# A change to a kernel

A Trainium2 kernel in raw Bass. Each change is traced through the code before it is run; then its result is given, and at the end why.

## The inputs

From the reference program:

~~~python
kernel_name = 'mk_decoder_preln_d2_seqx_r8_f8f5ca'
~~~

The reference program's inputs, by name, type and shape:

~~~text
x: float32 [8, 256, 256]
ctx_2048: float32 [8, 64, 256]
mask_BxS2_ff1: float32 [8, 64]
mask_BxS2_bk0: bool [8, 64]
L0_attn_w_qkv: float32 [256, 6144]
L0_attn_w_o: float32 [2048, 256]
L0_xattn_Wq: float32 [256, 256]
L0_xattn_bq: float32 [256]
L0_xattn_Wk: float32 [256, 256]
L0_xattn_bk: float32 [256]
L0_xattn_Wv: float32 [256, 256]
L0_xattn_bv: float32 [256]
L0_xattn_Wqf: float32 [64, 16]
L0_xattn_Wkf: float32 [64, 16]
L0_xattn_Wo: float32 [256, 256]
L0_xattn_bo: float32 [256]
L0_ffn_weight1: bfloat16 [704, 256]
L0_ffn_weight2: bfloat16 [704, 256]
L0_ffn_weight3: bfloat16 [256, 704]
L1_xattn_norm_w: float32 [256]
L1_xattn_wq: float32 [256, 256]
L1_xattn_wk: float32 [256, 256]
L1_xattn_wv: float32 [256, 256]
L1_xattn_wo: float32 [256, 256]
L1_xattn_wg: float32 [256, 256]
L1_ffn_c_fc: float32 [256, 1024]
L1_ffn_c_proj: float32 [256, 1024]
~~~

## The kernel

This version passes the check below. Parts that the changes do not touch are left out, as marked.

~~~python
from contextlib import ExitStack
import numpy as np
import concourse.bass as bass
from concourse import mybir
F32 = mybir.dt.float32
F16 = mybir.dt.float16
BF16 = mybir.dt.bfloat16
I32 = mybir.dt.int32
ALU = mybir.AluOpType
ACT = mybir.ActivationFunctionType
AX = mybir.AxisListType
RMAX = bass.bass_isa.ReduceOp.max
RADD = bass.bass_isa.ReduceOp.add
P = 128
B, S, D = 8, 256, 256
KT = D // P
ST = S // P
NT = B * ST
H, DH = 16, 128
M = 64
XH, XD = 16, 16
# ... lines 22 to 28 left out
SPLIT_TOP = 64.0
# ... lines 30 to 34 left out
STREAMS = 4
# ... lines 36 to 55 left out
def attention_part(nc, g, block):
    ctx = ExitStack()
    sb = lambda n, s, d=F32: ctx.enter_context(nc.sbuf_tensor(n, s, d))
    sem = g.sem
# ... lines 60 to 66 left out
    BLK = 64
# ... lines 68 to 70 left out
    QB = D // BLK
    FULL = FF // P
# ... lines 73 to 76 left out
    CHUNK = -(-BLOCKS // ROUNDS)
# ... lines 78 to 106 left out
    ctxt = sb("ctx_t", [P, KT, B * M])
# ... lines 108 to 111 left out
    bdk = sb("feature_k", [P, XH // KT * FD])
# ... lines 113 to 115 left out
    k0t = sb("k0_t", [P, KT, B * M])
    vaug = sb("v_aug", [P, NP, 2, XH, XD + 1])
    maski = sb("mask_words", [P, B * M], I32)
# ... lines 119 to 129 left out
    kv_parts = [[t[:, :, 0:XD] for t in kv_heads], [t[:, :, XD:XD + 1] for t in kv_heads]]
# ... lines 131 to 151 left out
    part = [sb("nf4_part0", [P, CHUNK * BLK], BF16), sb("nf4_part1", [P, CHUNK * BLK], BF16)]
# ... lines 153 to 155 left out
    bank = [g.PS[:, b, :] for b in range(8)]
    half2 = lambda ap: ap.rearrange("p (t n) -> p t n", t=2)
    qk_ps = bank[0:2]
    sc_ps = [half2(b) for b in bank[2:4]]
    sc_both = g.PS[:, 2:4, :].rearrange("p b (t n) -> p (b t) n", t=ST)
    xm_ps = [half2(b) for b in bank[4:6]]
    m_ps = bank[6]
# ... lines 163 to 168 stand in the diff
    mv_ready = sem("mv_ready")
    veps_ready = sem("veps_ready")
    rstd_ready = sem("rstd_ready")
    xn_ready = sem("xn_ready")
    xnt_full = sem("xnt_full")
    xnh_ready = sem("xnh_ready")
    xnl_ready = sem("xnl_ready")
# ... lines 176 to 182 left out
    whi_ready = sem("whi_ready")
    wlo_ready = sem("wlo_ready")
# ... lines 185 to 267 left out
    def _(sp):
# ... lines 269 to 312 left out
        def by_column(t, flat):
            places = []
            for n in range(2):
                at = n * FULL * QB
# ... lines 317 to 320 left out
            at = (2 * FULL + 1) * QB
            places.append((t[:, at:at + KT * R3].rearrange("p (k j) -> p k j", k=KT),
# ... lines 323 to 368 left out
    def _(pool):
# ... lines 370 to 387 left out
        def kept_bias(a):
            rows = slice(a * M, (a + 1) * M)
            own = vaug[rows, :, a, :, 0:XD]
            shape = [M, NP, XH, XD]
            nc.gpsimd.tensor_tensor(own, bv0[rows, :].rearrange("p (h e) -> p h e", e=XD).unsqueeze(1).broadcast_to(shape),
                                    keep0[rows, :].unsqueeze(2).unsqueeze(3).broadcast_to(shape),
                                    ALU.mult).then_inc(bias_kept, 1)
            pool.wait_ge(bias_kept, 2 * a + 1)
            nc.gpsimd.tensor_copy(vaug[rows, :, a, :, XD:XD + 1],
                                  keep0[rows, :].unsqueeze(2).unsqueeze(3).broadcast_to([M, NP, XH, 1])).then_inc(
# ... lines 398 to 400 left out
        nc.gpsimd.memset(g.v1[:, :, :, :, :], 0.0).then_inc(cleared, 1)
        pool.wait_ge(second_loads, 48)
        pool.wait_ge(cleared, 3)
        kept_bias(0)
        rstd_of(1)
        pool.wait_ge(rstd_ready, 2)
        kept_bias(1)
# ... lines 408 to 413 stand in the diff
        def step(i, c, h, nth, r):
            st, s1_ = Step(i, c), Step(i, c - 1)
            un = (st.u + 1) % 2
            for a in range(2):
                if preps(i, c, 2 + a):
                    pool.wait_ge(whi_ready, h * 2 + (3 + a))
                    weights_lo(un, a)
# ... lines 421 to 438 left out
    def _(act):
        def split_hi(u, h, a):
            for s in (2 * a, 2 * a + 1):
                last = nc.scalar.activation(wst[:, u, s, :], wst[:, u, s, :], ACT.Copy, scale=wsc[:, u, s:s + 1])
            last.then_inc(wscaled, 1)
            act.wait_ge(wscaled, h * 2 + (1 + a))
            nc.scalar.activation(whi[:, u, 2 * a:2 * a + 2], wst[:, u, 2 * a:2 * a + 2], ACT.Copy).then_inc(whi_ready, 1)
        def value_out_hi(u):
            nc.scalar.activation(mhi[:, u].rearrange("p k d -> p (k d)"), m_ps, ACT.Copy,
                                 scale=1.0 / SPLIT_TOP).then_inc(mhi_ready, 1)
        def token_half(t):
            act.wait_ge(xnt_full, t + 1)
            nc.scalar.activation(xnh[:, :, t * P:(t + 1) * P],
                                 qk_ps[t % 2][:, 0:KT * P].rearrange("p (k n) -> p k n", k=KT),
                                 ACT.Copy).then_inc(xnh_ready, 1)
# ... lines 454 to 465 left out
        for m in range(KT):
            act.wait_ge(k1_full, m + 1)
            nc.scalar.activation(g.k1t[:, m, :], bank[6 + m], ACT.Copy, scale=float(XD) ** -0.5).then_inc(k1_ready, 1)
        def key_values(q):
            act.wait_ge(kv_full, q + 1)
            for a in range(2):
                rows, cols = slice(a * FD, (a + 1) * FD), slice(a * (XD + 1), (a + 1) * (XD + 1))
                for b in range(2):
                    for e in range(2):
                        last = nc.scalar.activation(
                            g.kv0[rows, 2 * q + b, 4 * e:4 * e + 4, cols],
                            bank[4 + e][rows, 0:4 * 2 * 34].rearrange("p (j b c) -> p j b c", j=4, b=2)[:, :, b, cols],
                            ACT.Copy)
# ... lines 479 to 482 left out
        def score_rows(i, par):
            for s in range(2):
                act.wait_ge(qk_full, i * 2 + s + 1)
                nc.scalar.activation(qk[:, par, s, :], qk_ps[s], ACT.Copy).then_inc(qk_ready, 1)
        for t in range(NT - 2):
# ... lines 488 to 497 left out
            if t % 4 == 1:
                q = t // 4
                act.wait_ge(v1_full, q + 1)
                for a in range(2):
                    rows = slice(a * M, (a + 1) * M)
# ... lines 503 to 513 left out
        def step(i, c, h, nth, r):
# ... lines 515 to 528 left out
            if runs(i, 1):
# ... lines 530 to 533 left out
                nc.scalar.activation(nbias[:, :], nmax[:, :], ACT.Copy, bias=float(np.log(EXP_TOP)),
                                     scale=unscale[:, s1_.u, 0:1]).then_inc(nbias_ready, 1)
# ... lines 536 to 547 left out
            if known(i) and i == KV_HI:
                act.wait_ge(lin_step, 9)
                for n, (kv, hi, _) in enumerate(kv_parts):
                    nc.scalar.activation(hi, kv, ACT.Copy, scale=g.lin_scale[:, 1 + n:2 + n]).then_inc(kv_halves, 1)
            for n in range(2):
                if known(i) and i == ROUNDING[n]:
                    act.wait_ge(tern, 2)
                    nc.scalar.activation(tf[n], tf[n], ACT.Copy, bias=ROUND, scale=trec[:, n:n + 1]).then_inc(tround, 1)
# ... lines 556 to 565 left out
        def gated_weights(w):
            act.wait_ge(wt_full, w + 1)
            nc.scalar.activation(g.w12t[:, w // KT, w % KT, :], bank[w % 2].bitcast(BF16)[:, 0:FF],
                                 ACT.Copy).then_inc(wt_ready, 1)
# ... lines 570 to 579 left out
    def _(dve):
        def statistics(p):
            tiles = range(TP * p, TP * (p + 1))
            dve.wait_ge(x_loaded[p], 16)
            for t in tiles:
                nc.vector.bn_stats(stats[:, t, :], g.X[:, t, :]).then_inc(stats_ready, 1)
# ... lines 586 to 589 left out
            nc.vector.tensor_scalar(rstd[:, TP * p:TP * (p + 1)], mv[:, TP * p:TP * (p + 1), 1], LN_EPS, None,
                                    ALU.add).then_inc(veps_ready, 1)
# ... lines 592 to 594 left out
        def scales(u, h):
# ... lines 596 to 601 left out
            nc.vector.reciprocal(wsc[:, u, :], amall[:, u, :]).then_inc(recip_ready, 1)
# ... lines 603 to 615 left out
        def context_values(p):
# ... lines 617 to 619 left out
            for a in range(2):
                rows = slice(a * M, (a + 1) * M)
                own = vaug[rows, p, a, :, 0:XD]
                nc.vector.scalar_tensor_tensor(out=own, in0=bank[4 + p // 2][rows, p % 2 * D:(p % 2 + 1) * D]
                                               .rearrange("p (h e) -> p h e", e=XD), scalar=keep0[rows, p:p + 1], in1=own,
                                               op0=ALU.mult, op1=ALU.add).then_inc(vaug_ready, 1)
# ... lines 626 to 647 left out
        def block_sums():
            dve.wait_ge(s1_in, 16)
            nc.vector.tensor_reduce(srow[:, :], s1[:, :, :], AX.X, ALU.add).then_inc(nsum_ready, 1)
            nc.vector.tensor_reduce(smax[0:RB, :], s1[:, 0:2, :], AX.X, ALU.max).then_inc(nsum_ready, 1)
# ... lines 652 to 667 left out
        for t in range(NT):
# ... lines 669 to 679 left out
            if t == NT - 1:
                dve.wait_ge(cleared, 2)
                dve.wait_ge(block_max_ready, 3)
                nc.vector.reciprocal(divide[:, 0:BLOCKS], s1t[:, :]).then_inc(divide_ready, 1)
# ... lines 684 to 712 left out
        def level_part(r, k):
            cols = table[:, bass.ds(r * (CHUNK * BLK), CHUNK * BLK)]
            by_block = lambda ap: ap.rearrange("p (b w) -> p b w", w=BLK)
            scale = lambda t: t[:, bass.ds(r * CHUNK, CHUNK)].unsqueeze(2).broadcast_to([P, CHUNK, BLK])
# ... lines 717 to 719 left out
            if k == 0:
                nc.vector.tensor_tensor(by_block(cols), by_block(cols), scale(divide), ALU.mult).then_inc(lv, 1)
# ... lines 722 to 734 left out
            else:
# ... lines 736 to 740 left out
                nc.vector.tensor_tensor(pos[:, :], pos[:, :], neg[:, :], ALU.add).then_inc(lv, 1)
                done(3)
                nc.vector.tensor_tensor(by_block(cols), by_block(pos[:, :]), scale(repeat), ALU.mult).then_inc(lv, 1)
        def first_statistics(p):
            tiles = range(TP * p, TP * (p + 1))
            dve.wait_ge(x_added, STEPS - NP + p + 1)
            for t in tiles:
                nc.vector.bn_stats(stats[:, t, :], g.X[:, t, :]).then_inc(early_stats, 1)
# ... lines 749 to 752 left out
            nc.vector.tensor_scalar(rstd[:, TP * p:TP * (p + 1)], mv[:, TP * p:TP * (p + 1), 1], LN_EPS, None,
                                    ALU.add).then_inc(early_eps, 1)
# ... lines 755 to 760 left out
        def linear_scales():
# ... lines 762 to 768 left out
            nc.vector.scalar_tensor_tensor(out=top(0, 1), in0=top(0, 1), scalar=float(D), in1=top(2, 3), op0=ALU.mult,
                                           op1=ALU.add).then_inc(lin_step, 1)
# ... lines 771 to 774 left out
            nc.vector.reciprocal(lin_rec[:, :], top(2, 5)).then_inc(lin_step, 1)
# ... lines 776 to 783 left out
        def step(i, c, h, nth, r):
            st, s1_, s2 = Step(i, c), Step(i, c - 1), Step(i, c - 2)
            un = (st.u + 1) % 2
            if runs(i, 2):
                dve.wait_ge(exp_ready, i - 1)
                nc.vector.reciprocal(rrow[:, s2.par, :], rowsum[:, s2.par, :]).then_inc(rrh_ready, 1)
                with nc.allow_low_precision("the half that the other half corrects"):
                    nc.vector.reciprocal(rhl[:, s2.par, :, 0], rowsum[:, s2.par, :]).then_inc(rrh_ready, 1)
# ... lines 792 to 803 left out
            if runs(i, 1):
                dve.wait_ge(sc_full, i)
                nc.vector.tensor_reduce(nmax[:, :], sc_both, AX.X, ALU.max, negate=True).then_inc(nmax_ready, 1)
# ... lines 807 to 818 left out
            if runs(i, 2):
# ... lines 820 to 824 left out
                nc.vector.scalar_tensor_tensor(out=csum[:, :], in0=halves[:, :, 0], scalar=unscale[:, s2.u, 1:2],
                                               in1=csraw[:, :], op0=ALU.mult, op1=ALU.add).then_inc(csum_ready, 1)
# ... lines 827 to 871 left out
            if i == TERNARY:
                dve.wait_ge(tsum_in, 16)
                nc.vector.tensor_reduce(tall[:, :], trows[:, :, :].rearrange("p q s -> p s q"), AX.X,
                                        ALU.add).then_inc(tall_ready, 1)
# ... lines 876 to 879 left out
                nc.vector.reciprocal(trec[:, :], g.tscale[:, :]).then_inc(tern, 1)
                nc.vector.tensor_scalar(g.tscale255[:, :], g.tscale[:, 1:2], 1.0 / 255.0, None, ALU.mult)
                dve.wait_ge(mask_loaded, 16)
                nc.vector.tensor_copy(g.maskf[:, :, :], maski[:, :].rearrange("p (b m) -> p b m", m=M)).then_inc(mask_ready, 1)
                dve.wait_ge(mask_ready, 1)
                nc.vector.tensor_reduce(g.anykey[:, :], g.maskf[:, :, :], AX.X, ALU.max).then_inc(mask_ready, 1)
# ... lines 886 to 893 left out
                nc.vector.reciprocal(sprod[:, :], g.unhidden[:, :]).then_inc(hidden, 1)
# ... lines 895 to 899 left out
    def _(pe):
# ... lines 901 to 1005 left out
        def step(i, c, h, nth, r):
# ... lines 1007 to 1018 left out
            if runs(i, 2):
# ... lines 1020 to 1038 left out
                for b in range(2):
                    for t in range(ST):
                        at = (b * ST + t) * 2
# ... lines 1042 to 1068 left out
        def gated_weights(w):
# ... lines 1070 to 1075 left out
            for m in range(FULL):
                at = n * FULL * D + m * D + k * P
                nc.tensor.transpose(bank[w % 2].bitcast(BF16)[:, m * P:(m + 1) * P], table[:, at:at + P], g.identb[:, :])
# ... lines 1079 to 1082 left out
        for q in range(2):
            pe.wait_ge(wt_ready, 3 + q)
            for k in range(3 * q, 3 * q + 3):
                rows = min(P, FF - k * P)
                for n in range(KT):
                    at = k % 3 * D + n * P
                    src = table[:, W3 + n * FF + k * P:W3 + n * FF + k * P + rows]
                    last = nc.tensor.transpose(bank[q].bitcast(BF16)[0:rows, at:at + P], src, g.identb[:, :])
            last.then_inc(wt_full, 1)
    ctx.close()
def streams_part(nc, g, block):
    ctx = ExitStack()
    R = range(B)
    shared_by = lambda made: [made[b % STREAMS] for b in R]
    sb = lambda n, sh, d=F32: shared_by([ctx.enter_context(nc.sbuf_tensor(f"{n}_{s}", sh, d)) for s in range(STREAMS)])
    sem = g.sem
    HK = XH // KT
    xs = [g.X[:, ST * b:ST * (b + 1), :] for b in R]
    xn = sb("xn_stream", [P, ST, D])
    xt = sb("xt_stream", [P, KT, S])
    lin_xt = [g.first_xt[b] if b < STREAMS else xt[b] for b in R]
    ot = sb("ot_stream", [P, KT, S])
# ... lines 1105 to 1111 left out
    den = sb("den_stream", [P, ST, XH])
    shift = sb("shift_stream", [P, ST])
    small = sb("small_stream", [P, 16])
    PA = [g.PS[:, 2 * (b % STREAMS), :] for b in R]
    PB = [g.PS[:, 2 * (b % STREAMS) + 1, :] for b in R]
    both = [g.PS[:, 2 * (b % STREAMS):2 * (b % STREAMS) + 2, :] for b in R]
    tiles = lambda ap: ap.rearrange("p (t n) -> p t n", t=2)
    row_tiles = [slice(P // 2 * r, P // 2 * (r + 1)) for r in range(2)]
    xh = [xt[s][:, 0, :].bitcast(F16).rearrange("p (k n) -> p k n", k=KT) for s in R]
    xl = [xt[s][:, 1, :].bitcast(F16).rearrange("p (k n) -> p k n", k=KT) for s in R]
# ... lines 1122 to 1126 left out
    hl = lambda s, m: flat16(ot[s])[:, m] if m < 4 else flat16(qt[s])[:, m - 4]
# ... lines 1128 to 1131 left out
    pt = [mid[s][:, :] for s in R]
# ... lines 1133 to 1146 left out
    lin_o_full, lin_den, lin_rden, lin_o = (sem(f"lin_{k}") for k in ("o_full", "den", "rden", "o"))
    lin_ot_full, lin_ot, lin_out = (sem(f"lin_{k}") for k in ("ot_full", "ot", "out"))
    ffn_hi = sem("ffn_xt_hi")
    ffn_ab, ffn_tanh, ffn_u, ffn_h, ffn_hh, ffn_hl = (
        stream_sems(f"ffn_{k}") for k in ("ab", "tanh", "u", "h", "h_hi", "h_lo"))
    ffn_out = sem("ffn_out")
    fat_e_full, fat_max, fat_exp, fat_rsum, fat_p = (sem(f"fat_{k}") for k in ("e_full", "max", "exp", "rsum", "p"))
# ... lines 1154 to 1161 stand in the diff
    twot = lambda k: [sem(f"ter_{k}{t}") for t in range(ST)]
    ter_h_full, ter_relu, ter_sq, ter_max, ter_scale = (twot(k) for k in ("h_full", "relu", "sq", "max", "scale"))
    ter_n, ter_nt_full, ter_nt, ter_out = (twot(k) for k in ("n", "nt_full", "nt", "out"))
    ter_first_added = sem("ter_first_added")
    stored = sem("stored")
    NORM = ["stats", "aggr", "eps", "sh", "xn", "lo"]
    ROWS_BY_SCALAR = ("mem", "ter")
    row_shift = {k: sem(f"{k}_row_shift") for k in ROWS_BY_SCALAR}
    def norm_work(layer, after, more):
        return [f"{layer}_stats DVE .66 {after}", f"{layer}_aggr DVE .16", f"{layer}_eps DVE .08", f"{layer}_pow POOL .67",
                *([f"{layer}_sh DVE .12", f"{layer}_xn ACT .98"] if layer in ROWS_BY_SCALAR else [f"{layer}_xn DVE .65"]),
                f"{layer}_turn PE .47"] + [f"{layer}_{w}" for w in more]
    work = norm_work("lin", "", ["bias POOL 1.25 lin_xn", "xt ACT .49 lin_turn"])
    work += ["lin_q PE 1.83", "lin_qt ACT .74", "lin_f0 PE 1.0", "lin_h0 ACT .5 lin_f0", "lin_h1 ACT .5",
             "lin_l0 DVE .61 lin_h0", "lin_l1 DVE .61 lin_h1", "lin_f1 PE 1.0", "lin_h2 ACT .5", "lin_h3 ACT .5",
             "lin_l2 DVE .61 lin_h2", "lin_l3 DVE .61 lin_h3", "lin_o PE 1.5", "lin_den DVE .17", "lin_rden DVE .27",
             "lin_on DVE .75", "lin_ot PE .47", "lin_ote ACT .49", "lin_out PE 1.83", "lin_add DVE .6 lin_out lin_bias"]
    work += norm_work("ffn", "lin_add", ["xt ACT .49", "lo DVE .6"])
    for place in range(2 * FFT + 3):
        for back, part in enumerate(("ab PE .87", "tanh ACT .29", "u DVE .33", "h DVE .39", "hi ACT .32", "lo POOL .64")):
# ... lines 1182 to 1186 left out
                work += [f"ffn_{name}{m} {length} {after}"]
    work += [f"ffn_out PE 3.03 ffn_lo{FFT - 1}", "ffn_add DVE .67"]
    work += norm_work("fat", "ffn_add", ["xt ACT .49", "e PE 1.74 fat_xn"])
    work += ["fat_max DVE .61", "fat_exp ACT .9", "fat_rsum DVE .08", "fat_p DVE .52", "fat_pt PE .45 fat_p fat_xt",
             "fat_pte ACT .49", "fat_out PE 1.83", "fat_add DVE .6"]
    work += norm_work("mem", "fat_add", ["xt ACT .74"])
# ... lines 1193 to 1200 stand in the diff
        work += [f"ter{t}_{w}" for w in ("h PE 1.74" + (" ter0_nte ter0_add" if t else ""), "max DVE 1.13", "m0 DVE .12",
                                         f"relu ACT 1.0 ter{t}_max", f"c0 DVE .24 ter{t}_m0", "c1 DVE .08",
                                         f"sq ACT 1.04 ter{t}_relu ter{t}_c1", "n DVE .6", "nt PE .45", "nte ACT .91",
                                         "out PE .9", "add DVE .4")]
    turns = turns_by_engine(work)
    def in_turns(eng, stage):
# ... lines 1207 to 1213 left out
    by_head = lambda s: prob[s].rearrange("p (h m) -> p h m", m=M)
    norms = {"lin": lin, "ffn": ffn, "fat": fat, "mem": mem, "ter": ter}
    tile_of = lambda layer: int(layer[3:])
# ... lines 1217 to 1223 left out
    def _(pool):
        def stage(s, name, layer, part):
            if part == "pow":
                ln = norms[layer]
                pool.wait_ge(ln["veps"], nth_norm(layer, s))
                nc.gpsimd.tensor_tensor(rstd[s][:, :], rstd[s][:, :], g.neg_half[:, 0:ST], ALU.pow).then_inc(
                    ln["rstd"], 1)
            elif layer == "ffn":
                m = int(part[2:])
                rows = min(P, FF - m * P)
# ... lines 1234 to 1244 stand in the diff
                nc.gpsimd.tensor_tensor(xs[s][:, :, :], xs[s][:, :, :], g.bo0[:, :, :], ALU.add).then_inc(
                    bias_added, 1)
        in_turns("POOL", stage)
    @block.scalar
    def _(act):
        def stage(s, name, layer, part):
            if part == "xn":
                act.wait_ge(row_shift[layer], n[s])
                for t in range(ST):
                    last = nc.scalar.activation(xn[s][:, t, :], xs[s][:, t, :], ACT.Identity, bias=shift[s][:, t:t + 1],
                                                scale=rstd[s][:, t:t + 1])
                last.then_inc(norms[layer]["xn"], 1)
            elif part == "xt":
                ln = norms[layer]
                act.wait_ge(ln["xt_full"], nth_norm(layer, s))
                if layer in ("lin", "fat"):
                    nc.scalar.activation(xt[s][:, :, :], tiles(PA[s]), ACT.Copy).then_inc(ln["xt_ready"], 1)
                elif layer == "mem":
                    for k in range(KT):
                        last = nc.scalar.activation(xt[s][:, k, :], tiles(PA[s])[:, k, :], ACT.Copy,
                                                    scale=g.normw[:, k:k + 1])
                    last.then_inc(mem["xt_ready"], 1)
                else:
                    nc.scalar.activation(xh[s], tiles(PA[s]), ACT.Copy).then_inc(ffn_hi if layer == "ffn" else ter_hi, 1)
            elif name == "lin_qt":
                act.wait_ge(lin_q_full, n[s])
                for m in range(KT):
                    last = nc.scalar.activation(qt[s][:, m, :], tiles(PB[s])[:, m, :], ACT.Identity,
                                                bias=g.bq_scaled[:, m:m + 1], scale=g.lin_scale[:, 0:1])
                last.then_inc(lin_q, 1)
            elif layer == "lin" and part.startswith("h"):
                j = int(part[1:])
                act.wait_ge(lin_f_full[j // 2], n[s])
                nc.scalar.activation(qh[s][:, 2 * j:2 * j + 2, :], tiles((PA, PB)[j % 2][s]), ACT.Relu).then_inc(lin_fh[j], 1)
            elif name == "lin_ote":
                act.wait_ge(lin_ot_full, n[s])
                nc.scalar.activation(ot[s][:, :, :], tiles(PA[s]), ACT.Copy).then_inc(lin_ot, 1)
            elif layer == "ffn" and part.startswith("tanh"):
# ... lines 1283 to 1285 left out
                nc.scalar.activation(ht[s][0:rows, m, :], (PB, PA)[m % 2][s][0:rows, 0:S], ACT.Tanh,
                                     scale=0.5).then_inc(ffn_tanh[s], 1)
            elif layer == "ffn" and part.startswith("hi"):
# ... lines 1289 to 1291 left out
                nc.scalar.activation(hh[s][0:rows, m, :], ht[s][0:rows, m, :], ACT.Copy).then_inc(ffn_hh[s], 1)
# ... lines 1293 to 1298 left out
            elif name == "fat_pte":
                act.wait_ge(fat_pt_full, n[s])
                nc.scalar.activation(attt[s], tiles(PA[s]), ACT.Copy).then_inc(fat_pt, 1)
            elif name == "mem_qt":
                act.wait_ge(mem_q_full, n[s])
                nc.scalar.activation(qt[s][:, :, :], tiles(PB[s]), ACT.Copy).then_inc(mem_q, 1)
            elif name == "mem_ge":
                act.wait_ge(mem_g_full, n[s])
                nc.scalar.activation(gate[s][:, :, :], tiles(PA[s]), ACT.Tanh, scale=0.5).then_inc(mem_g, 1)
            elif part == "exp":
                t = tile_of(layer)
                act.wait_ge(mem_sub[t], n[s])
                nc.scalar.activation(prob[s], prob[s], ACT.Exp).then_inc(mem_exp[t], 1)
            elif part == "pte":
                t = tile_of(layer)
# ... lines 1314 to 1324 stand in the diff
                nc.scalar.activation(hid[s], both[s].rearrange("p b n -> p (b n)"), ACT.Relu,
                                     scale=g.tscale[:, 0:1]).then_inc(ter_relu[t], 1)
            elif part == "sq":
                t = tile_of(layer)
                act.wait_ge(ter_relu[t], n[s])
                act.wait_ge(ter_scale[t], n[s])
                nc.scalar.activation(hid[s], hid[s], ACT.Square, scale=small[s][:, 7:8]).then_inc(ter_sq[t], 1)
            elif part == "nte":
                t = tile_of(layer)
                act.wait_ge(ter_nt_full[t], n[s])
                nc.scalar.activation(numt[s], PA[s].bitcast(F16), ACT.Copy).then_inc(ter_nt[t], 1)
        in_turns("ACT", stage)
    @block.vector
    def _(dve):
        heads = lambda ap: ap.rearrange("p (h e) -> p h e", e=XD)
        spread = lambda ap: ap.unsqueeze(2).broadcast_to([P, XH, XD])
        scores = lambda s: both[s].rearrange("p b (h m) -> p (b h) m", m=M)
        with_sums = lambda bank: bank[:, 0:XH * (XD + 1)].rearrange("p (h c) -> p h c", c=XD + 1)
        nc.vector.tensor_tensor(g.mask4[:, :], g.headmask[:, 0:4], g.headmask[:, 4:8], ALU.add).then_inc(mask4_ready, 1)
        dve.wait_ge(mask4_ready, 1)
        before = {"ffn": lin["added"], "fat": ffn["added"], "mem": fat["added"], "ter": mem["added"]}
        def norm_stage(s, layer, part):
# ... lines 1347 to 1359 left out
            elif part == "eps":
                dve.wait_ge(norm_step[s], s // STREAMS * 2 * len(norms) + 2 * nth)
                if layer == "mem":
                    nc.vector.tensor_scalar(rstd[s][:, :], mv[s][:, :, 1], 1.0 + 1e-6, LN_EPS * 1e-6, ALU.mult,
                                            ALU.add).then_inc(ln["veps"], 1)
                else:
                    nc.vector.tensor_scalar(rstd[s][:, :], mv[s][:, :, 1], LN_EPS, None, ALU.add).then_inc(
# ... lines 1367 to 1377 left out
            elif part == "lo" and layer in ("ffn", "ter"):
                dve.wait_ge(ffn_hi if layer == "ffn" else ter_hi, n[s])
                nc.vector.tensor_tensor(xl[s], tiles(PA[s]), xh[s], ALU.subtract).then_inc(ln["xt_ready"], 1)
        def add_bank(s, full, bank, layer):
            dve.wait_ge(full, n[s])
            nc.vector.tensor_tensor(xs[s][:, :, :], xs[s][:, :, :], tiles(bank[s]), ALU.add).then_inc(
                norms[layer]["added"], 1)
        def stage(s, name, layer, part):
            if part in NORM:
                norm_stage(s, layer, part)
            elif layer == "lin" and part[0] == "l" and part != "lo":
                j = int(part[1:])
                dve.wait_ge(lin_fh[j], n[s])
                nc.vector.scalar_tensor_tensor(out=ql[s][:, 2 * j:2 * j + 2, :], in0=tiles((PA, PB)[j % 2][s]), scalar=0.0,
                                               in1=qh[s][:, 2 * j:2 * j + 2, :], op0=ALU.max,
                                               op1=ALU.subtract).then_inc(lin_f[j], 1)
            elif name == "lin_den":
                dve.wait_ge(lin_o_full, n[s])
                for t, bank in enumerate((PA[s], PB[s])):
                    last = nc.vector.tensor_scalar(den[s][:, t, :], with_sums(bank)[:, :, XD], g.lin_scale[:, 3:4], None,
                                                   ALU.add)
                last.then_inc(lin_den, 1)
            elif name == "lin_rden":
                dve.wait_ge(lin_den, n[s])
                nc.vector.reciprocal(den[s][:, :, :], den[s][:, :, :]).then_inc(lin_rden, 1)
            elif name == "lin_on":
                dve.wait_ge(lin_rden, n[s])
                for t, bank in enumerate((PA[s], PB[s])):
                    last = nc.vector.scalar_tensor_tensor(out=heads(xn[s][:, t, :]), in0=with_sums(bank)[:, :, 0:XD],
                                                          scalar=g.lin_scale[:, 4:5], in1=spread(den[s][:, t, :]),
# ... lines 1408 to 1412 left out
            elif name == "ffn_add":
                dve.wait_ge(ffn_out, n[s])
                nc.vector.scalar_tensor_tensor(out=xs[s][:, :, :], in0=tiles(PB[s]), scalar=g.unhidden[:, :],
                                               in1=xs[s][:, :, :], op0=ALU.mult, op1=ALU.add).then_inc(ffn["added"], 1)
            elif layer == "ffn" and part.startswith("u"):
# ... lines 1418 to 1420 left out
                nc.vector.scalar_tensor_tensor(out=ht[s][0:rows, m, :], in0=ht[s][0:rows, m, :], scalar=1.0,
                                               in1=(PB, PA)[m % 2][s][0:rows, 0:S], op0=ALU.add,
                                               op1=ALU.mult).then_inc(ffn_u[s], 1)
            elif layer == "ffn" and part.startswith("h"):
# ... lines 1425 to 1427 left out
                nc.vector.scalar_tensor_tensor(out=ht[s][0:rows, m, :], in0=ht[s][0:rows, m, :],
                                               scalar=g.half_hidden[0:rows, :],
                                               in1=(PB, PA)[m % 2][s][0:rows, S:2 * S], op0=ALU.mult,
                                               op1=ALU.mult).then_inc(ffn_h[s], 1)
            elif name == "fat_max":
                dve.wait_ge(fat_e_full, n[s])
                nc.vector.tensor_reduce(small[s][:, 0:2], tiles(PB[s]), AX.X, ALU.max, negate=True).then_inc(fat_max, 1)
            elif name == "fat_rsum":
                dve.wait_ge(fat_exp, n[s])
                nc.vector.reciprocal(small[s][:, 2:4], small[s][:, 2:4]).then_inc(fat_rsum, 1)
# ... lines 1438 to 1445 left out
            elif name == "mem_kbd":
                for k in range(KT):
                    last = nc.vector.tensor_tensor(
                        kbd[s][:, k], g.k1t[:, k, M * s:M * (s + 1)].unsqueeze(1).broadcast_to([P, HK // 2, M]),
                        g.mask4[:, :].unsqueeze(2).broadcast_to([P, HK // 2, M]), ALU.mult)
                last.then_inc(mem_kbd, 1)
            elif name == "mem_go":
                dve.wait_ge(mem_out, n[s])
                nc.vector.scalar_tensor_tensor(out=gate[s][:, :, :], in0=gate[s][:, :, :], scalar=1.0, in1=tiles(PB[s]),
                                               op0=ALU.add, op1=ALU.mult).then_inc(mem_go, 1)
            elif name == "mem_add":
                dve.wait_ge(mem_go, n[s])
                nc.vector.scalar_tensor_tensor(out=xs[s][:, :, :], in0=gate[s][:, :, :], scalar=0.5, in1=xs[s][:, :, :],
                                               op0=ALU.mult, op1=ALU.add).then_inc(mem["added"], 1)
            elif layer in ("mem0", "mem1"):
                memory_stage(s, tile_of(layer), part)
            elif layer in ("ter0", "ter1"):
                ternary_stage(s, tile_of(layer), part)
        def memory_stage(s, t, part):
            if part == "max":
                dve.wait_ge(mem_s_full[t], n[s])
                nc.vector.tensor_reduce(den[s][:, t, :], scores(s), AX.X, ALU.max).then_inc(mem_max[t], 1)
            elif part == "sub":
# ... lines 1469 to 1480 stand in the diff
                nc.vector.tensor_reduce(small[s][:, 4:5], both[s], AX.XY, ALU.max).then_inc(
                    ter_max[t], 1)
            elif part == "m0":
                dve.wait_ge(ter_max[t], n[s])
                nc.vector.tensor_scalar(small[s][:, 5:6], small[s][:, 4:5], g.tscale[:, 0:1], float(np.sqrt(1e-5)),
                                        ALU.mult, ALU.max).then_inc(ter_step[s], 1)
            elif part == "c0":
                dve.wait_ge(ter_step[s], s // STREAMS * 3 * ST + 3 * t + 1)
                nc.vector.reciprocal(small[s][:, 6:7], small[s][:, 5:6]).then_inc(ter_step[s], 1)
# ... lines 1490 to 1495 left out
            elif part == "n":
                dve.wait_ge(ter_sq[t], n[s])
                nc.vector.tensor_scalar(num[s], hid[s], ROUND, -ROUND, ALU.add, ALU.add).then_inc(ter_n[t], 1)
            elif part == "add":
                dve.wait_ge(ter_step[s], s // STREAMS * 3 * ST + 3 * t + 3)
                dve.wait_ge(ter_out[t], n[s])
                last = nc.vector.scalar_tensor_tensor(out=xs[s][:, t, :], in0=PB[s][:, 0:D],
                                                      scalar=small[s][:, 9 + t:10 + t], in1=xs[s][:, t, :],
                                                      op0=ALU.mult, op1=ALU.add)
                last.then_inc(ter["added"] if t == ST - 1 else ter_first_added, 1)
        in_turns("DVE", stage)
    @block.tensor
    def _(pe):
# ... lines 1509 to 1526 left out
        def stage(s, name, layer, part):
            if part == "turn":
                pe.wait_ge(norms[layer]["xn"], nth_norm(layer, s))
                turn_xn(PA, s).then_inc(norms[layer]["xt_full"], 1)
# ... lines 1531 to 1534 left out
            elif name in ("lin_f0", "lin_f1"):
# ... lines 1536 to 1541 left out
                for a in range(2):
                    for r, rows in enumerate(row_tiles):
                        m = 2 * r + a
                        last = nc.tensor.matmul(tiles((PA, PB)[r][s])[:, a, :], g.bdq[rows, m * P:(m + 1) * P],
                                                qt[s][rows, k, :], start=True, stop=True)
                last.then_inc(lin_f_full[k], 1)
            elif name == "lin_o":
                for j in range(4):
                    pe.wait_ge(lin_f[j], n[s])
                for t in range(ST):
                    for j in range(XH // 2):
                        last = pair_matmuls(nc, (PA, PB)[t][s][:, j * 34:(j + 1) * 34],
# ... lines 1554 to 1556 left out
            elif name == "lin_ot":
                pe.wait_ge(lin_o, n[s])
                turn_xn(PA, s).then_inc(lin_ot_full, 1)
            elif name == "lin_out":
                pe.wait_ge(lin_ot, n[s])
                tokens_first(PB[s], ot[s], g.wo0).then_inc(lin_out, 1)
            elif layer == "ffn" and part.startswith("ab"):
# ... lines 1564 to 1569 left out
                bank = (PB, PA)[m % 2][s]
# ... lines 1571 to 1593 left out
            elif name == "fat_pt":
                pe.wait_ge(fat["xt_ready"], n[s])
                pe.wait_ge(fat_p, n[s])
                for i in range(KT):
                    for j in range(KT):
                        last = nc.tensor.transpose(tiles(PA[s])[:, j, i * P:(i + 1) * P],
                                                   att[s][:, i, j * P:(j + 1) * P], g.ident[:, :])
                last.then_inc(fat_pt_full, 1)
            elif name == "fat_out":
                pe.wait_ge(fat_pt, n[s])
                tokens_first(PB[s], xt[s], attt[s]).then_inc(fat_out, 1)
            elif name == "mem_q":
                pe.wait_ge(mem["xt_ready"], n[s])
                features_first(PB[s], g.wq1, xt[s]).then_inc(mem_q_full, 1)
            elif name == "mem_g":
                tokens_first(PA[s], xt[s], g.wg1).then_inc(mem_g_full, 1)
            elif name == "mem_out":
                pe.wait_ge(mem_o[1], n[s])
                tokens_first(PB[s], ot[s], g.wo1).then_inc(mem_out, 1)
            elif layer in ("mem0", "mem1"):
                memory_stage(s, tile_of(layer), part)
            elif layer in ("ter0", "ter1"):
                ternary_stage(s, tile_of(layer), part)
        def memory_stage(s, t, part):
            if part == "s":
# ... lines 1619 to 1622 left out
                else:
                    pe.wait_ge(mem_o[0], n[s])
                for bank, rows in zip((PA[s], PB[s]), row_tiles):
                    nc.tensor.matmul(bank.rearrange("p (h m) -> p h m", m=M), g.ones[rows, :],
                                     g.maskb[rows, s:s + 1, :].broadcast_to([P // 2, HK, M]),
                                     start=True, stop=False)
                for k in range(KT):
                    for r, rows in enumerate(row_tiles):
                        last = nc.tensor.matmul(tiles((PA, PB)[r][s])[:, k, :], qt[s][rows, k, t * P:(t + 1) * P],
                                                kbd[s][rows, k].rearrange("p h m -> p (h m)"), start=False,
# ... lines 1633 to 1639 stand in the diff
                                               prob[s][:, at:at + P], g.ident[:, :])
                last.then_inc(mem_pt_full[t], 1)
            elif part == "o":
# ... lines 1643 to 1651 stand in the diff
                if t == 0:
                    pe.wait_ge(ter["xt_ready"], n[s])
                else:
                    pe.wait_ge(ter_nt[0], n[s])
                    pe.wait_ge(ter_first_added, n[s])
                for hf in range(2):
                    for k in range(KT):
                        for half, x in enumerate((xh[s], xl[s])):
                            last = nc.tensor.matmul((PA, PB)[hf][s], x[:, k, t * P:(t + 1) * P],
# ... lines 1661 to 1663 left out
            elif part == "nt":
                pe.wait_ge(ter_n[t], n[s])
                for j in range(F2T):
                    last = nc.tensor.transpose(PA[s].bitcast(F16)[:, j * P:(j + 1) * P], num[s][:, j * P:(j + 1) * P],
# ... lines 1668 to 1675 left out
        in_turns("PE", stage)
    ctx.close()
def turns_by_engine(work):
    names, engine, length, after = [], [], [], []
# ... lines 1680 to 1685 left out
        after.append([j for d in before or names[-2:-1] for j in made[d]])
# ... lines 1687 to 1696 left out
    nth = {(b, e): sum(engine[i] == e for i in early) if b < STREAMS else 0 for b in range(B) for e in ENGINES}
# ... lines 1698 to 1723 left out
def decoder(nc, a, out):
# ... lines 1725 to 1727 left out
    sb = lambda n, s, d=F32: ctx.enter_context(nc.sbuf_tensor(n, s, d))
# ... lines 1729 to 1736 left out
    g.sem = part_sem
# ... lines 1738 to 1741 left out
    g.X = sb("X", [P, NT, D])
# ... lines 1743 to 1746 left out
    g.kv0 = sb("kv0", [P, B, XH // 2, 34])
    halves = B * XH * 17
# ... lines 1749 to 1753 left out
    g.kvh, g.kvl = (flat[:, n * B * XH * 17:(n + 1) * B * XH * 17].rearrange("p (b j c) -> p b j c", j=XH // 2, c=34)
                    for n in range(2))
    g.lin_scale = sb("lin_scale", [P, 5])
    g.bq_scaled = sb("bq0_scaled", [P, KT])
    g.k1t = sb("k1_t", [P, KT, B * M])
    g.v1 = sb("v1", [P, B, XH // 2, 2, XD])
# ... lines 1760 to 1765 stand in the diff
    g.w3t = sb("w3_t", [P, FFT, D], BF16)
    g.unhidden = sb("hidden_unscale", [P, 1])
    g.half_hidden = sb("half_hidden_scale", [P, 1])
    g.t1 = sb("ternary1", [P, KT, F2], F16)
    g.t2 = sb("ternary2_t", [P, F2T, D], F16)
    g.tscale = sb("ternary_scale", [P, 2])
# ... lines 1772 to 1785 left out
    g.headmask = table("headmask", XH // KT)
# ... lines 1787 to 1789 left out
    g.PS = ctx.enter_context(nc.psum_tensor("banks", [P, 8, 512], F32))
# ... lines 1791 to 1796 left out
def kernel(**inputs):
# ... lines 1798 to 1800 left out
    def block_diagonal(w):
        out = np.zeros((XH // KT, XD, XH // KT, FD), w.dtype)
        for h in range(XH // KT):
# ... lines 1804 to 1806 left out
    head_of_row = np.arange(P)[:, None] // XD == np.arange(XH // KT)[None, :]
    host = {
        "x_d": x["x"],
        "ctx_t": x["ctx_2048"].reshape(B * M, D).T,
# ... lines 1811 to 1837 left out
~~~

## The check

Each version is built for the chip and then run in the instruction-level simulator with its race detector on. The run must end, and the outputs must be finite and agree with the reference within bounds. A version can fail by a data race, a semaphore race, a deadlock, NaN or inf, wrong values, a read of memory that it has not written, or a refusal by the build. The simulator fills memory that was never written with NaN and refuses most reads of bytes that still belong to an earlier tile.

## Change 1, to the kernel above

~~~diff
--- before.py
+++ after.py
@@ -163,6 +163,7 @@
     cs_ps = bank[7]
     w_loaded = [sem("w_loaded0"), sem("w_loaded1")]
     x_loaded = [sem(f"x_loaded{p}") for p in range(NP)]
+    own_ones_set = sem("own_ones_set")
     consts_ready, ident_clear, ident_ready = sem("consts_ready"), sem("ident_clear"), sem("ident_ready")
     late_loads, mask_loaded = sem("late_loads"), sem("mask_loaded")
     stats_ready = sem("stats_ready")
@@ -408,6 +409,10 @@
         rstd_of(2)
         nc.gpsimd.memset(g.kv0[:, :, :, :], 0.0).then_inc(cleared, 1)
         rstd_of(3)
+        nc.gpsimd.memset(g.own_ones[:, :, :], 0.0).then_inc(own_ones_set, 1)
+        for a in range(2):
+            pool.wait_ge(own_ones_set, a + 1)
+            nc.gpsimd.memset(g.own_ones[a * M:(a + 1) * M, a, :], 1.0).then_inc(own_ones_set, 1)
         for a in range(2):
             pool.wait_ge(whi_ready, a + 1)
             weights_lo(0, a)
@@ -1154,8 +1159,8 @@
     fat_pt_full, fat_pt, fat_out = (sem(f"fat_{k}") for k in ("pt_full", "pt", "out"))
     mem_q_full, mem_q, mem_g_full, mem_g, mem_kbd = (sem(f"mem_{k}") for k in ("q_full", "q", "g_full", "g", "kbd"))
     two = lambda k: [sem(f"mem_{k}{t}") for t in range(ST)]
-    mem_s_full, mem_max, mem_sub, mem_exp, mem_sum, mem_rden, mem_pn = (
-        two(k) for k in ("s_full", "max", "sub", "exp", "sum", "rden", "pn"))
+    mem_s_full, mem_max, mem_sub, mem_exp, mem_rden = (
+        two(k) for k in ("s_full", "max", "sub", "exp", "rden"))
     mem_pt_full, mem_pt, mem_o_full, mem_o = (two(k) for k in ("pt_full", "pt", "o_full", "o"))
     mem_out, mem_go = (sem(f"mem_{k}") for k in ("out", "go"))
     ter_hi = sem("ter_xt_hi")
@@ -1193,8 +1198,8 @@
     work += ["mem_q PE 1.8", "mem_kbd DVE .67 fat_add", "mem_g PE 1.74 mem_xt", "mem_qt ACT .49 mem_q", "mem_ge ACT .49 mem_g"]
     for t in range(ST):
         work += [f"mem{t}_{w}" for w in ("s PE 1.19" + (" mem_qt mem_kbd mem_ge" if t == 0 else ""),
-                                         "max DVE 1.13", "sub DVE 1.14", "exp ACT .96", "sum DVE 1.13", "rd DVE .17",
-                                         "pn POOL 1.86", "pt PE 1.02", "pte ACT .92", "o PE .58", "ote ACT .36")]
+                                         "max DVE 1.13", "sub DVE 1.14", "exp ACT .96", "pt PE 1.02", "pte ACT .92",
+                                         "o PE 1.16", "rs DVE .42", "on DVE .42")]
     work += ["mem_out PE 1.83", "mem_go DVE .6", "mem_add DVE .6"]
     work += norm_work("ter", "mem_add", ["xt ACT .49", "lo DVE .6"])
     for t in range(ST):
@@ -1234,11 +1239,6 @@
                 pool.wait_ge(ffn_hh[s], nth_tile(s, m))
                 nc.gpsimd.tensor_tensor(hl(s, m)[0:rows], ht[s][0:rows, m, :], hh[s][0:rows, m, :],
                                         ALU.subtract).then_inc(ffn_hl[s], 1)
-            elif part == "pn":
-                t = tile_of(layer)
-                pool.wait_ge(mem_rden[t], n[s])
-                nc.gpsimd.tensor_tensor(by_head(s), by_head(s), den[s][:, t, :].unsqueeze(2).broadcast_to([P, XH, M]),
-                                        ALU.mult).then_inc(mem_pn[t], 1)
             elif name == "lin_bias":
                 if s >= STREAMS:
                     pool.wait_ge(lin["xn"], nl[s])
@@ -1314,11 +1314,6 @@
                 act.wait_ge(mem_pt_full[t], n[s])
                 nc.scalar.activation(pt[s], both[s].rearrange("p b n -> p (b n)"),
                                      ACT.Copy).then_inc(mem_pt[t], 1)
-            elif layer in ("mem0", "mem1") and part == "ote":
-                t = tile_of(layer)
-                act.wait_ge(mem_o_full[t], n[s])
-                nc.scalar.activation(ot[s][:, :, t * P:(t + 1) * P], PA[s][:, 0:KT * P].rearrange("p (k n) -> p k n", k=KT),
-                                     ACT.Copy, scale=g.anykey[:, s:s + 1]).then_inc(mem_o[t], 1)
             elif part == "relu":
                 t = tile_of(layer)
                 act.wait_ge(ter_max[t], n[s])
@@ -1469,12 +1464,15 @@
                 dve.wait_ge(mem_max[t], n[s])
                 nc.vector.tensor_tensor(by_head(s), scores(s), den[s][:, t, :].unsqueeze(2).broadcast_to([P, XH, M]),
                                         ALU.subtract).then_inc(mem_sub[t], 1)
-            elif part == "sum":
-                dve.wait_ge(mem_exp[t], n[s])
-                nc.vector.tensor_reduce(den[s][:, t, :], by_head(s), AX.X, ALU.add).then_inc(mem_sum[t], 1)
-            elif part == "rd":
-                dve.wait_ge(mem_sum[t], n[s])
-                nc.vector.reciprocal(den[s][:, t, :], den[s][:, t, :]).then_inc(mem_rden[t], 1)
+            elif part == "rs":
+                dve.wait_ge(mem_o_full[t], n[s])
+                nc.vector.reciprocal(xt[s][:, t, :], PA[s][:, KT * P:2 * KT * P]).then_inc(mem_rden[t], 1)
+            elif part == "on":
+                dve.wait_ge(mem_rden[t], n[s])
+                by_tile = lambda ap: ap.rearrange("p (k n) -> p k n", k=KT)
+                nc.vector.scalar_tensor_tensor(out=ot[s][:, :, t * P:(t + 1) * P], in0=by_tile(PA[s][:, 0:KT * P]),
+                                               scalar=g.anykey[:, s:s + 1], in1=by_tile(xt[s][:, t, :]), op0=ALU.mult,
+                                               op1=ALU.mult).then_inc(mem_o[t], 1)
         def ternary_stage(s, t, part):
             if part == "max":
                 dve.wait_ge(ter_h_full[t], n[s])
@@ -1633,7 +1631,7 @@
                                                 stop=k == KT - 1)
                 last.then_inc(mem_s_full[t], 1)
             elif part == "pt":
-                pe.wait_ge(mem_pn[t], n[s])
+                pe.wait_ge(mem_exp[t], n[s])
                 for j in range(XH // 2):
                     at = (j % 4 // 2 * 4 + j // 4 * 2 + j % 2) * P
                     last = nc.tensor.transpose((PA, PB)[j // 4][s][:, j % 4 * P:(j % 4 + 1) * P],
@@ -1643,9 +1641,9 @@
                 pe.wait_ge(mem_pt[t], n[s])
                 for j in range(XH // 2):
                     rows = slice(j % 4 * 2 * XD, (j % 4 + 1) * 2 * XD)
-                    last = nc.tensor.matmul(PA[s][rows, j // 4 * P:(j // 4 + 1) * P],
-                                            g.v1[:, s, j].rearrange("p a e -> p (a e)"), pt[s][:, j * P:(j + 1) * P],
-                                            start=True, stop=True)
+                    for at, values in ((j // 4, g.v1[:, s, j]), (KT + j // 4, g.own_ones[:, :, :])):
+                        last = nc.tensor.matmul(PA[s][rows, at * P:(at + 1) * P], values.rearrange("p a e -> p (a e)"),
+                                                pt[s][:, j * P:(j + 1) * P], start=True, stop=True)
                 last.then_inc(mem_o_full[t], 1)
         def ternary_stage(s, t, part):
             if part == "h":
@@ -1760,6 +1758,7 @@
     g.maskf = sb("mask_words_f", [P, B, M])
     g.maskb = sb("mask_bias", [P, B, M], BF16)
     g.ones = sb("ones", [P, P], BF16)
+    g.own_ones = sb("own_ones", [P, 2, XD])
     g.mask4 = sb("headmask4", [P, 4])
     g.anykey = sb("any_key", [P, B])
     g.w12t = sb("w12_t", [P, 2, KT, FF], BF16)
~~~

### Trace

1. The hunks in order.
- New semaphore `own_ones_set`.
- GPSIMD: three memsets of `g.own_ones`, with waits on `own_ones_set`.
- `mem_sum` and `mem_pn` removed; `mem_rden` stays.
- Work list per tile becomes s, max, sub, exp, pt, pte, o, rs, on.
- GPSIMD "pn" removed (wait `mem_rden`, write `prob`, increment `mem_pn`).
- ScalarE "ote" removed (wait `mem_o_full`, read `PA`, write `ot`, increment `mem_o`).
- VectorE "sum" and "rd" replaced by "rs" (reads `PA` columns 256:512, writes `xt[s][:, t, :]`) and "on" (reads `PA` 0:256 and `xt`, writes `ot`, increments `mem_o`).
- PE "pt" waits on `mem_exp`.
- PE "o" adds a matmul per j with `g.own_ones` into `PA` block `KT + j // 4`.
- New fp32 tensor `g.own_ones`, [128, 2, 16].

2. The memsets. The zero memset makes `own_ones_set` 1. Trip a=0 waits for 1, writes partitions 0:64 of `[:, 0, :]`, count 2. Trip a=1 waits for 2, writes partitions 64:128 of `[:, 1, :]`, count 3. Each wait can be met by one increment only, since only one memset is in flight. All 128 bytes per partition are written.

3. Who orders the final memset before PE reads `own_ones`? Nothing waits for count 3. The Trainium skill, "GPSIMD Engine Reference", warns that consecutive Pool instructions are not a barrier between the Q7 cores; completion gates only what waits on the instruction's semaphore. In the printed lines, later Pool instructions span all 128 partitions and carry increments, for example `pow ... .then_inc(ln["rstd"], 1)` of the "mem" norm. That page gives the queue as FIFO per core, with completion needing all eight cores, so that increment follows each core's share of the memset. The chain runs rstd, sh, xn, turn, xt, q, qt, s, on to "o"; the wait on `rstd` itself is in lines 1367 to 1377, left out. The hand-over between `attention_part` and `streams_part` (lines 1791 to 1796) is also left out. The printed lines show no race here, and the closing is indirect.

4. The "o" matmuls by hand. j=0: rows 0:32, at 0 gives columns 0:128, at 2 gives 256:384. j=3: rows 96:128, same columns. j=4: rows 0:32, at 1 gives 128:256, at 3 gives 384:512. j=7: rows 96:128, 128:256 and 384:512. All 128 × 512 fp32 of the bank are written once. The stationary operand is [128, 32] fp32, the same shape and dtype as `g.v1[:, s, j]`. Every matmul has `start=True, stop=True`. The Trainium skill, "PSUM — Partial Sum Buffer", states that a first matmul clears the bits over bank × quadrant but leaves the data; nothing accumulates here, so earlier blocks survive. All contract over 128 partitions, so there is a single row tile.

5. May PE overwrite `PA` 256:512 then? Those columns hold transposes j=2,3 of "pt". ScalarE "pte" reads `both[s]` whole and increments `mem_pt[t]`; "o" opens with `pe.wait_ge(mem_pt[t], n[s])`. That wait covers the new columns.

6. The arithmetic. `pt` block j has on its partitions (a, m): two heads of 64 keys. `own_ones[p, a, e]` is 1 where p lies in a·64:(a+1)·64. Output row (a, e) is therefore the sum over m of exp for head a of the pair, per token column. It sits on the same rows as the value product for j, 256 columns further. "rs" writes reciprocals of columns 256:512 to a [128, 256] slice; `by_tile` splits it (k n) with k=2, matching `PA` 0:256 and `ot[s][:, :, t*P:(t+1)*P]`. Since `prob` holds exp(score − max), each sum lies between 1 and 64: the reciprocal is finite. `anykey` moves into the scalar operand and multiplies as before.

7. Operands. "rs" has one PSUM input and fp32 SBUF output. "on" has one PSUM tensor, one SBUF tensor and an SBUF pointer scalar, all starting at partition 0. `xt` and `ot` are fp32 by the default of `sb`, so no low-precision output arises.

8. `xt[s]` as scratch: earlier readers. PE "mem_q" and "mem_g" read it. "mem_q" reaches "s" through `mem_q_full` and `mem_q`. "mem_g" increments `mem_g_full`, ScalarE "ge" waits on it, and "s" for t=0 must follow "ge" because it overwrites `PA`; those waits are in lines 1619 to 1622, left out. Independently, the Trainium skill, "TensorE: Matmul & The Clock Gate", states that matmuls complete in program order, so `mem_o_full[0]`, which "rs" waits on, comes after both. The ScalarE write of `xt` precedes via `mem["xt_ready"]`. Ordered.

9. `xt[s]`: later writers. t=0 uses `xt[:, 0, :]`, t=1 uses `xt[:, 1, :]`, disjoint. The "ter" layer writes `xh` and `xl` into these bytes. The chain is "on" t=0, `mem_o[0]`, PE "s" t=1, on to "on" t=1, `mem_o[1]`, `mem_out`, `mem_go`, `mem["added"]`, ter norm, `xt_full`, ScalarE write. Both reads of `xt` complete first. "on" reads what "rs" wrote only after `dve.wait_ge(mem_rden[t], n[s])`.

10. Waits lost with removed blocks.
- "pt" now reads `prob` after `mem_exp[t]`, which ScalarE increments after `mem_sub[t]`; VectorE's reads of both banks are done before the transposes overwrite them.
- `den[s][:, t, :]`: written by "max", last read by "sub" under `mem_max`; the following chain is behind `mem_sub`.
- "sub" for t=1 overwrites `prob`: it follows `mem_s_full[1]`, hence `mem_o[0]`, hence "pt", "pte" and "o" of t=0. If `prob` and `pt` alias (the definition of `prob` is left out), the same chain holds.
- "s" for t=1 overwrites `PA` after `pe.wait_ge(mem_o[0], n[s])`, now raised by "on", which follows "rs". Both PSUM reads are finished.
- "mem_out" waits `mem_o[1]`; the t=0 half of `ot` is covered by the earlier wait on `mem_o[0]`.
- ScalarE no longer touches `PA` during "rs" and "on", so no two engines share that bank.

11. Counts and schedule. `mem_rden[t]` and `mem_o[t]` each gain one increment per stream, from VectorE only, and are waited on at `n[s]`. The definition of `n` and most of `turns_by_engine` are left out. Default dependencies take the previous name, `names[-2:-1]`, so the chain s to on matches the waits, with "s" t=1 after "on" t=0 and "mem_out" after "on" t=1. The part names "rs" and "on" fall outside `NORM` and reach `memory_stage` through `layer in ("mem0", "mem1")`; `lin_on` is matched by full name. No printed wait forms a cycle. New lengths reorder streams, which own separate banks and buffers.

12. Space and semaphores: 128 bytes more per partition; four semaphores fewer, one more.

13. Weighing. No fault is certain. The riskiest new access is PE's read of `g.own_ones`, whose last increment nobody awaits; it closes through the later GPSIMD increment of `ln["rstd"]` and the chain to `pe.wait_ge(mem_pt[t], n[s])`. Next is the scratch use of `xt`, closed by `mem_o_full[t]` and `mem_rden[t]`. A data race is the remaining possibility; the forecast is a pass.

Verdict before the run: it passes the check (chance of passing: 85 in 100).

### Result

The version failed with a data race.

~~~text
RaceCondition: Serialization hazard (Pool instruction with Q7 core 0 writing SBUF partitions 64-79 then Pool instruction with Q7 core 4 writing SBUF partitions 64-79): the earlier instruction is Pool instruction #28 and engine Pool is only synchronized with Pool instructions through #27 when the current instruction issues; two Q7 cores both reading, or both writing, the same 16 SBUF partitions at the same time can corrupt data and hang the Pool engine (seen on trn2 hardware). Make the Pool engine wait for the earlier instruction's completion before it issues the current one.
Earlier instruction:
I-287 :  PL Memset wait:S[own_ones_set]>=2 out=[dt.float32@own_ones_set+2064:[[32, 64], [1, 16]]] mode=Const constant=1065353216  update:S[own_ones_set]++1
Current instruction:
I-289 :  PL TensorTensor wait:S[whi_ready]>=1 out=[dt.float16@head_weights_lo_set:[[2048, 128], [1, 512]]] in=[dt.float32@head_weights_set:[[2048, 128], [1, 512]], dt.float16@head_weights_hi_set:[[2048, 128], [1, 512]]] op=AluOpType.subtract  update:S[wlo_ready]++1
~~~

## Trying a fix

The message pairs I-287, the `own_ones` memset of trip a=1, with I-289, the first subtraction of `weights_lo(0, a)`. I-287 starts at partition 64 (2064 is 64 rows of 32 elements plus 16), so its core 0 writes partitions 64-79. I-289 starts at partition 0, so its core 4 writes the same partitions. They touch different tensors, yet two cores write one group of 16 partitions. Inside the loop each trip waits for the memset before it, but nothing waits for count 3: I-289 waits only for `whi_ready`, which says nothing of memset #28. The added loop's last memset set this off. A repair must make Pool wait for that completion before its next compute instruction. Directly after the loop covers both trips of `weights_lo` and everything later. The other added memsets are already separated by waits.

~~~diff
--- before.py
+++ after.py
@@ -414,4 +414,5 @@
             pool.wait_ge(own_ones_set, a + 1)
             nc.gpsimd.memset(g.own_ones[a * M:(a + 1) * M, a, :], 1.0).then_inc(own_ones_set, 1)
+        pool.wait_ge(own_ones_set, 3)
         for a in range(2):
             pool.wait_ge(whi_ready, a + 1)
~~~

The three memsets raise `own_ones_set` to exactly 3, so the wait is reachable and cannot pass before I-287 completes. It depends on Pool's own earlier work only, hence no deadlock. Every later Pool increment now also follows the finished `own_ones`, which strengthens the indirect order towards PE. The remaining risk is a fault that this early stop hid, in the stream waits, the scratch use of `xt` or the left-out scheduling; the trace found those ordered, so a pass is expected. Chance of passing: 87 in 100.

The patched version passed the check.

The run confirms that `pool.wait_ge(own_ones_set, 3)` removes the hazard and that no other fault shows in this check; the patched version was not run on a chip. The wait cures the fault with a real order, keeps the whole change and gives up only the overlap of the last memset with `weights_lo(0, a)`. The forecast's "the trace found those ordered" goes too far for scheduling: step 11 notes most of `turns_by_engine` as left out. The try's "A repair must make Pool wait" was too strong: with the slice at partition 64 set first and the slice at partition 0 last, each memset still waiting for the one before it, the last memset would start at partition 0 as I-289 does. That order was not run.

## Why change 1 failed

The rule comes from the message: two Q7 cores may not both write, or both read, the same 16 partitions at once, even in different tensors. Before the change, the last Pool write whose operands are printed ahead of `weights_lo(0, a)` was the `g.kv0` memset, which starts at partition 0 as I-289 does, so the same core served each group in both; the body of `rstd_of(3)`, called between them, is left out. On trn2 the overlap has been seen to corrupt data and hang the engine.

The trace in hindsight. Step 3 found the gap, "Nothing waits for count 3", but asked only who orders the memset before PE's read, and ended "The printed lines show no race here". No step visited the memset's neighbour on the same engine, `weights_lo(0, a)`, printed directly below. Step 2 listed "partitions 64:128" and stopped at count 3.

The unchecked assumption was that two Pool instructions on different tensors need no order, which for partitions that both write, or both read, holds without a wait only if the same core serves them in both. The printed code hinted at it: `pool.wait_ge(rstd_ready, 2)` stands between `rstd_of(1)` and `kept_bias(1)`, whose printed operands do not include `rstd`; the body of `rstd_of` is left out, so the purpose of that wait is inferred.

Step 13's "No fault is certain" was false: the order is missing whatever the timing, and the riskiest new access was not PE's read but the memset beside `weights_lo(0, a)`. The recounts stand: 128 bytes, four semaphores fewer and one more, the column ranges of step 4. The pass of the patched version, which adds one Pool wait and leaves the rest of the change alone, agrees with steps 4 to 10.

To carry over. When a change adds a GPSIMD compute instruction, compare its start partition with those of the Pool compute instructions before and after it that may overlap it in time, whatever tensors they touch: where two different cores would both write, or both read, the same 16 partitions, put a Pool wait for the earlier one's completion, direct or through a chain, or an explicit drain on Pool between them before it issues the later one.
